# A change to a kernel

A Trainium2 kernel in raw Bass for eight cores. Each change is traced through the code before it is run; then its result is given, and at the end why.

## The inputs

From the reference program:

~~~python
kernel_name = 'mk_seq_postln_d1_jaxref_1024_2afbf0'
def setup_inputs(seed: int = 0):
    np.random.seed(seed)
    _w = jnp.asarray
    def _L0_attn_setup():
        import jax, jax.numpy as jnp
        import numpy as np
        EPS = 1e-06
        N_HEADS = 16
        def elu_feature_map(x):
            return jax.nn.elu(x) + 1.0
        key = jax.random.key(seed)
        ks = jax.random.split(key, 5)
        B, S, D = (4, 4096, 1024)
        scale = 1.0 / np.sqrt(D)
        x = jax.random.normal(ks[0], (B, S, D), dtype=jnp.float32)
        Wq = jax.random.normal(ks[1], (D, D), dtype=jnp.float32) * scale
        Wk = jax.random.normal(ks[2], (D, D), dtype=jnp.float32) * scale
        Wv = jax.random.normal(ks[3], (D, D), dtype=jnp.float32) * scale
        Wo = jax.random.normal(ks[4], (D, D), dtype=jnp.float32) * scale
        return {'x': x, 'Wq': Wq, 'Wk': Wk, 'Wv': Wv, 'Wo': Wo}
    _L0_attn_in = _L0_attn_setup()
    def _L0_ffn_setup():
        import jax, jax.numpy as jnp
        import numpy as np
        DIM = 1024
        HIDDEN = 3072
        SCALE = 1.0 / 127.0
        def _dequant(w_int, dtype):
            return w_int.astype(dtype) * jnp.asarray(SCALE, dtype)
        key = jax.random.key(seed)
        k_x, k_g, k_u, k_d = jax.random.split(key, 4)
        x = jax.random.normal(k_x, (4, 2048, DIM), dtype=jnp.float32)
        w_gate = jax.random.randint(k_g, (HIDDEN, DIM), -127, 128, dtype=jnp.int32)
        w_up = jax.random.randint(k_u, (HIDDEN, DIM), -127, 128, dtype=jnp.int32)
        w_down = jax.random.randint(k_d, (DIM, HIDDEN), -127, 128, dtype=jnp.int32)
        return {'x': x, 'w_gate': w_gate, 'w_up': w_up, 'w_down': w_down}
    _L0_ffn_in = _L0_ffn_setup()
    _d = {
        "L0_attn_x": _L0_attn_in["x"],
        "L0_attn_Wq": _L0_attn_in["Wq"],
        "L0_attn_Wk": _L0_attn_in["Wk"],
        "L0_attn_Wv": _L0_attn_in["Wv"],
        "L0_attn_Wo": _L0_attn_in["Wo"],
        "L0_ffn_w_gate": _L0_ffn_in["w_gate"],
        "L0_ffn_w_up": _L0_ffn_in["w_up"],
        "L0_ffn_w_down": _L0_ffn_in["w_down"],
    }
    _x0 = _d["L0_attn_x"]
    _d["L0_attn_x"] = jax.random.normal(jax.random.fold_in(jax.random.key(seed), 1), (16, 2048, 1024), dtype=_x0.dtype)
    del _x0
    return _d
~~~

## The kernel

This version passes the check below. Parts that the changes do not touch are left out, as marked.

~~~python
import contextlib
import numpy as np
import concourse.bass as bass
import concourse.mybir as mybir
from concourse.bass_utils import run_bass_kernel_spmd
F32 = mybir.dt.float32
BF16 = mybir.dt.bfloat16
I32 = mybir.dt.int32
AF = mybir.ActivationFunctionType
ALU = mybir.AluOpType
NCORES = 8
SEQ = 2048
NSEQ = 2
D = 1024
NJ = 8
# ... lines 16 to 18 left out
NM = 24
TOKENS = NSEQ * SEQ
TILE = 512
NT = TOKENS // TILE
TPS = SEQ // TILE
CPT = TILE // 128
NCH = SEQ // 128
NP = NJ // 2
INV127 = 1.0 / 127.0
EPS_ATTN = 1e-6
EPS_LN = 1e-5
SB0 = 2176
NLN = 6
NSTG = 3
# ... lines 33 to 38 stand in the diff
        o += [("K", t, c) for c in range(CPT)]
    for t in (0, 1):
        o += [("V", t, c) for c in range(CPT)]
    for t in (0, 1):
        o += [("Q", t, p) for p in range(NP)]
    for t in range(2, NT):
# ... lines 45 to 70 stand in the diff
    return o
def bank_places():
    place, used, last = {}, [0] * 4, -1
    wide = False
    for n, g in enumerate(tensor_order()):
        if g == ("A", 1, 0):
# ... lines 77 to 84 left out
def ln_places():
    place, slot = {}, {}
    free = list(range(NLN))
    for g in tensor_order():
        if g[0] in "OD":
            place[g] = len(place)
            if g[0] == "O":
                slot[g[1:]] = free.pop(0)
            else:
                free.append(slot[g[1:]])
    return place, slot
def build_program():
    nc = bass.Bass("TRN2", target_bir_lowering=False,
                   detect_race_conditions=False, dynamic_dma_scratch_size=2048)
    x_hbm = nc.dram_tensor("x", [TOKENS, D], F32, kind="ExternalInput")
    xt_hbm = nc.dram_tensor("xt", [NT, 128, NJ * TILE], F32, kind="ExternalInput")
    w_imgs = {n: nc.dram_tensor(n, [128, NJ * D], F32, kind="ExternalInput")
              for n in ("wq", "wk", "wv", "wo")}
    wi_imgs = {n: nc.dram_tensor(n, [NM, 128, D], I32, kind="ExternalInput")
               for n in ("wgi", "wui", "wdi")}
    out_hbm = nc.dram_tensor("out", [TOKENS, D], F32, kind="ExternalOutput")
    scr_gu = nc.dram_tensor("scr_gu", [NM, 128, 2 * D], BF16)
    scr_q = nc.dram_tensor("scr_q", [TPS, 128, NJ * TILE], BF16)
    place = bank_places()
    kq_no = kq_places()
    ln_no, ln_slot = ln_places()
    with contextlib.ExitStack() as ctx:
        E = ctx.enter_context
        def at(name, kb, shape, dtype):
# ... lines 114 to 119 stand in the diff
        wk = at("wk_sb", 64, [128, NJ, D], BF16)
        wv = at("wv_sb", 80, [128, NJ, D], BF16)
        wq = at("wq_sb", 96, [128, NJ, D], BF16)
        wd = at("wd_sb", 64, [128, NM, D], BF16)
        wo = at("wo_sb", 112, [128, NJ, D], BF16)
        wgu = at("wgu", 112, [128, 4, 2 * D], BF16)
        xT = at("xT", 128, [128, 3, NJ, TILE], BF16)
        h_fm = at("h_fm", 128, [128, NM, TILE], BF16)
        xt_stage = at("xt_stage", 152, [128, 2, D], F32)
        x_f32 = at("x_f32", 152, [128, 2, D], F32)
        v_tm = at("v_tm", 160, [128, 4, D], BF16)
        ln1T = at("ln1T", 160, [128, NJ, TILE], BF16)
        q_stage = at("q_stage", 168, [128, NP, 2, TILE], BF16)
        outb = at("outb", 168, [128, 2, D], F32)
        wst = at("wst", 176, [128, NSTG, D], F32)
        wbf = at("wbf", 188, [128, NSTG, D], BF16)
        texp = at("texp", 194, [128, 3, D], BF16)
        z_f32 = at("z_f32", 200, [128, D], F32)
        zbd = at("zbd", 204, [128, NSEQ, NJ, 128], BF16)
        kvt_bd = at("kvt_bd", 208, [128, NJ, 128], BF16)
        ksum = at("ksum", 210, [128, D], F32)
        ksum_bf = at("ksum_bf", 214, [128, D], BF16)
        silu_b = at("silu_b", 218, [128, 2, TILE], BF16)
        stats = at("stats", 220, [128, 4, 16], F32)
        consts = at("consts", 220.5, [128, 4], F32)
        ones = at("ones", 220.625, [128, HD], BF16)
        ln1_bf = [at(f"ln1_bf{i}", kb, [128, D], BF16)
                  for i, kb in enumerate((210, 212, 214, 216, 188, 190))]
        a_mat = (a_mat0, a_mat1)
        wst_i = wst[:].bitcast(I32)
        ps = [E(nc.psum_tensor(f"ps{i}", [128, D], F32)) for i in range(4)]
        def S(name):
            return E(nc.semaphore(name))
        pair_done = [S(f"pair_done{i}") for i in range(4)]
        pair_free = [S(f"pair_free{i}") for i in range(4)]
        pe_kv = S("pe_kv")
        dve_const, dve_xt, dve_w, dve_min = S("dve_const"), S("dve_xt"), S("dve_w"), S("dve_min")
        dve_kvt, dve_zbd, dve_rz = S("dve_kvt"), S("dve_zbd"), S("dve_rz")
        dve_bn, dve_var, dve_ln = S("dve_bn"), S("dve_var"), S("dve_ln")
# ... lines 159 to 164 stand in the diff
        d_wbf = [S(f"d_wbf{i}") for i in range(NSTG)]
        d_qst = [S(f"d_qst{i}") for i in range(NP)]
        d_ql = S("d_ql")
        d_x = [S(f"d_x{i}") for i in range(2)]
        d_lt = [S(f"d_lt{i}") for i in range(2)]
        d_out = [S(f"d_out{i}") for i in range(2)]
        d_gu = [S(f"d_gu{i}") for i in range(4)]
        def done(kind, t, i):
            p, n = place[kind, t, i]
            return pair_done[p], n + 1
        def freed(kind, t, i):
            p, n = place[kind, t, i]
            return pair_free[p], n + 1
# ... lines 178 to 196 stand in the diff
            def job(n):
                r = n % NSTG
# ... lines 199 to 204 stand in the diff
                    else:
                        if n < JOB_WD:
                            m, gi = divmod(n - JOB_GU, 2)
                            src = wi_imgs[("wgi", "wui")[gi]][m]
                        else:
                            src = wi_imgs["wdi"][n - JOB_WD]
                        e.dma_start(wst_i[:, r, :], src).then_inc(d_wst[r], 16)
                k = n - NSTG - JOB_GU
                if 0 <= k < 2 * NM:
                    m, gi = divmod(k, 2)
                    e.wait_ge(pool_w, JOB_GU + k + 1)
                    e.dma_start(scr_gu[m, :, gi * D:(gi + 1) * D], wbf[:, k % NSTG, :]
                                ).then_inc(d_wbf[k % NSTG], 16)
            def store_q(t, p):
                e.wait_ge(*freed("Q", t, p))
                e.dma_start(scr_q[t - TPS, :, p * D:(p + 1) * D],
                            q_stage[:, p, :, :].rearrange("p a b -> p (a b)")
                            ).then_inc(d_qst[p], 16)
            def load_q(t):
                e.wait_ge(*done("O", t - TPS, 3))
                for p in range(NP):
                    e.wait_ge(d_qst[p], 16 * (t - TPS + 1))
                e.dma_start(q_fm[:, t - TPS, :, :].rearrange("p a b -> p (a b)"),
                            scr_q[t - TPS]).then_inc(d_ql, 16)
            def load_x(t, c):
                n = 2 * t + c // 2
                if n:
                    pt, pc = (t, c - 2) if c >= 2 else (t - 1, c + 2)
                    e.wait_ge(dve_ln, ln_no["O", pt, pc] + 1)
                else:
                    e.wait_ge(dve_xt, 4 * NT)
                tok0 = t * TILE + c * 128
                e.dma_start(x_f32[:, c % 2, :], x_hbm[tok0:tok0 + 128, :]).then_inc(d_x[c % 2], 16)
            def transpose_ln1(t, c):
                n = 2 * t + c // 2
                e.wait_ge(dve_ln, ln_no["O", t, c] + 1)
                if t:
                    e.wait_ge(*done("G", t - 1, NM - 1))
# ... lines 243 to 248 left out
            def load_slab(t, m):
                if t == 0:
                    for k in (2 * m, 2 * m + 1):
                        e.wait_ge(d_wbf[k % NSTG], 16 * (k // NSTG + 1))
                if t or m >= 4:
                    e.wait_ge(*(done("G", t, m - 4) if m >= 4 else done("G", t - 1, NM - 4 + m)))
                else:
                    e.wait_ge(*done("A", 1, NJ - 1))
                e.dma_start(wgu[:, m % 4, :], scr_gu[m]).then_inc(d_gu[m % 4], 16)
            def store_out(t, c):
                e.wait_ge(dve_ln, ln_no["D", t, c] + 1)
                tok0 = t * TILE + c * 128
                e.dma_start(out_hbm[tok0:tok0 + 128, :], outb[:, c % 2, :]).then_inc(d_out[c % 2], 16)
            for s in range(4):
                load_xt(0, s)
                load_w(2 * s)
                load_w(2 * s + 1)
            for s in range(4):
# ... lines 267 to 321 stand in the diff
                for m in range(NM):
                    if m + 4 < NM:
                        load_slab(t, m + 4)
                    if t == 0 and n < JOB_WD + NM:
                        job(n)
                        n += 1
                    if t and m == 0:
                        store_out(t - 1, 2)
                    if t and m == 2:
                        store_out(t - 1, 3)
                    if t + 1 < NT and m in (3, 4):
                        load_x(t + 1, m - 3)
                    if m == 10 and TPS <= t + 2 < NT:
                        load_q(t + 2)
# ... lines 336 to 344 stand in the diff
                    transpose_ln1(t + 1, 2)
                    transpose_ln1(t + 1, 3)
                else:
                    for c in range(CPT):
                        store_out(t, c)
            e.wait_ge(d_out[0], 16 * 2 * NT)
            e.wait_ge(d_out[1], 16 * 2 * NT)
        def tensor_program(e):
            def claim(kind, t, i):
                p, n = place[kind, t, i]
                if n:
                    e.wait_ge(pair_free[p], n)
                if p == 3 and (kind, t, i) != ("K", 0, 3):
                    e.wait_ge(dve_kvt, 4)
                return ps[p], pair_done[p]
# ... lines 360 to 365 stand in the diff
                                      w[:, j, hl * 512:(hl + 1) * 512],
# ... lines 367 to 388 stand in the diff
                mm.then_inc(sem, 1)
            def kv(t, c):
                n = CPT * t + c
                e.wait_ge(*freed("K", t, c))
                e.wait_ge(*freed("V", t, c))
                if n == 0:
                    e.wait_ge(*freed("K", 0, 3))
                elif n == NCH:
                    e.wait_ge(dve_kvt, 2)
                for i in range(NJ):
                    mm = e.matmul(kv_ps[:, i * 128:(i + 1) * 128],
                                  v_tm[:, n % 4, i * 128:(i + 1) * 128],
                                  k_tm[:, n % 8, i * 128:(i + 1) * 128],
                                  start=(n % NCH == 0 and i % 4 == 0), stop=(n % NCH == NCH - 1),
                                  skip_group_check=True)
                mm.then_inc(pe_kv, 1)
            def s_group(s):
                out, sem = claim("S", s, 0)
                e.wait_ge(pool_ksb, s + 1)
                e.wait_ge(dve_const, 1)
                for i in range(NJ):
                    mm = e.matmul(out[:, i * HD:(i + 1) * HD], ksum_bf[:, i * 128:(i + 1) * 128],
                                  ones[:], start=True, stop=True)
                mm.then_inc(sem, 1)
            def a_group(s, i):
                out, sem = claim("A", s, i)
                e.wait_ge(dve_kvt, 2 * (s + 1))
                e.wait_ge(pool_w, NJ)
                for hl in range(2):
                    mm = e.matmul(out[:, hl * 512:(hl + 1) * 512], kvt_bd[:, i, :],
                                  wo[:, i, hl * 512:(hl + 1) * 512], start=True, stop=True)
                mm.then_inc(sem, 1)
            def z_group(t, p):
                s = t // TPS
                out, sem = claim("Z", t, p)
                if t < TPS:
                    e.wait_ge(*freed("Q", t, p))
                else:
                    e.wait_ge(d_ql, 16 * (t - TPS + 1))
                e.wait_ge(dve_zbd, 2 * (s + 1))
                for hl in range(2):
                    i = 2 * p + hl
                    mm = e.matmul(out[:, hl * 512:(hl + 1) * 512], zbd[:, s, i, :],
                                  q_fm[:, t % TPS, i, :], start=True, stop=True)
                mm.then_inc(sem, 1)
            def o_group(t, c):
                s = t // TPS
                out, sem = claim("O", t, c)
                e.wait_ge(pool_q, NP * (t + 1))
                e.wait_ge(*freed("A", s, NJ - 1))
                e.wait_ge(*freed("A", s, NJ - 2))
                for i in range(NJ):
                    for hl in range(2):
                        mm = e.matmul(out[:, hl * 512:(hl + 1) * 512],
                                      q_fm[:, t % TPS, i, c * 128:(c + 1) * 128],
                                      a_mat[s][:, i, hl * 512:(hl + 1) * 512],
                                      start=(i == 0), stop=(i == NJ - 1))
                mm.then_inc(sem, 1)
            def gu_group(t, m):
                out, sem = claim("G", t, m)
# ... lines 449 to 453 left out
                    for j in range(NJ):
                        mm = e.matmul(out[:, gi * 512:(gi + 1) * 512],
                                      wgu[:, m % 4, gi * D + j * 128:gi * D + (j + 1) * 128],
                                      ln1T[:, j, :], start=(j == 0), stop=(j == NJ - 1))
# ... lines 458 to 468 stand in the diff
                                      wd[:, m, hl * 512:(hl + 1) * 512],
                                      start=(m == 0), stop=(m == NM - 1))
# ... lines 471 to 480 stand in the diff
                                      xT[:, 0, j, c * 128:(c + 1) * 128],
                                      wk[:, j, hl * 512:(hl + 1) * 512],
                                      start=(j == 0), stop=(j == NJ - 1))
                    if j == NJ - 1:
                        mm.then_inc(pair_done[c], 1)
            for c in range(CPT):
                k_group(1, c)
            for c in range(CPT):
                v_group(0, c)
                if c:
                    kv(0, c - 1)
            for c in range(CPT):
                v_group(1, c)
                if c:
                    kv(1, c - 1)
                else:
                    kv(0, 3)
            for p in range(NP):
                q_group(0, p)
                if p == 0:
                    kv(1, 3)
            for p in range(NP):
                q_group(1, p)
# ... lines 504 to 547 stand in the diff
                    gu_group(t, m)
# ... lines 549 to 556 stand in the diff
                    o_group(t + 1, 3)
                    d_group(t, 2)
                    d_group(t, 3)
                else:
                    for c in range(CPT):
# ... lines 562 to 573 stand in the diff
                              w_stage[:, n % 8, :]).then_inc(dve_w, 1)
            def elu_fin(kind, t, i, out):
                n = kq_no[kind, t, i]
                p, u = place[kind, t, i]
# ... lines 578 to 582 left out
            def k_fin(t, c):
                n = CPT * t + c
# ... lines 585 to 587 left out
                elu_fin("K", t, c, k_tm[:, n % 8, :])
            def q_fin(t, p):
                if t < TPS:
                    out = q_fm[:, t, 2 * p:2 * p + 2, :]
                else:
                    out = q_stage[:, p, :, :]
                    if t > TPS:
                        e.wait_ge(d_qst[p], 16 * (t - TPS))
                elu_fin("Q", t, p, out.rearrange("p a b -> p (a b)"))
            def kvt_fin(s):
                e.wait_ge(pe_kv, NCH * (s + 1))
                if s:
                    e.wait_ge(*done("A", 0, NJ - 1))
# ... lines 601 to 605 left out
            def zbd_fin(s):
                p, u = place["S", s, 0]
                e.wait_ge(pair_done[p], u + 1)
                for b in range(2):
                    hs = slice(64 * b, 64 * b + 64)
                    cp = e.tensor_copy(zbd[hs, s, :, hs],
                                       ps[p][hs, 0:512].rearrange("p (i d) -> p i d", i=NJ))
                    cp.then_inc(dve_zbd, 1)
                e.wait_ge(dve_zbd, 2 * (s + 1))
                e.nop().then_inc(pair_free[p], 1)
            def recip(t, p, k):
                if k == 0:
                    e.wait_ge(*freed("Z", t, p))
# ... lines 619 to 631 left out
            def out_fin(t, c):
                p, u = place["O", t, c]
                x = x_f32[:, c % 2, :]
                e.wait_ge(d_x[c % 2], 16 * (2 * t + c // 2 + 1))
                e.wait_ge(pair_done[p], u + 1)
                e.scalar_tensor_tensor(x, ps[p][:], 1.0, x, ALU.mult, ALU.add
                                       ).then_inc(pair_free[p], 1)
                e.wait_ge(pair_free[p], u + 1)
                if t == 0 and c == 2:
                    e.wait_ge(*done("S", 1, 0))
                elif t == 0 and c == 0:
                    e.wait_ge(pool_ksb, 2)
                layer_norm(ln_no["O", t, c], x, ln1_bf[ln_slot[t, c]][:])
            def down_fin(t, c):
# ... lines 646 to 650 left out
                else:
                    for r in range(NP):
                        e.wait_ge(d_qst[r], 16 * TPS)
# ... lines 654 to 658 left out
            def h_fin(t, m):
                p, u = place["G", t, m]
                e.wait_ge(act_silu, NM * t + m + 1)
# ... lines 662 to 670 left out
            for s in range(4):
                cast_xt(0, s)
                cast_w(2 * s)
            for c in range(CPT):
                k_fin(0, c)
                cast_xt(1, c)
            for c in range(CPT):
                k_fin(1, c)
                cast_w(8 + 2 * c)
            for n in range(16, 24, 2):
                cast_w(n)
            for s in range(4):
# ... lines 683 to 718 stand in the diff
                    h_fin(t, m)
                    if t + 1 < NT:
                        for m0, p in Z_AT.items():
# ... lines 722 to 729 stand in the diff
                    out_fin(t + 1, 3)
                    down_fin(t, 2)
                    down_fin(t, 3)
                else:
                    for c in range(CPT):
                        down_fin(t, c)
        def scalar_program(e):
            def cast_w(n):
                e.wait_ge(d_w[n % 8], 16 * (n // 8 + 1))
                e.activation((wk, wv, wq)[n // 8][:, n % 8, :], w_stage[:, n % 8, :],
                             AF.Copy).then_inc(act_w, 1)
            def expo(kind, t, i):
                n = kq_no[kind, t, i]
                p, u = place[kind, t, i]
                e.wait_ge(pair_done[p], u + 1)
                if n >= 3:
                    before = [g for g, k in kq_no.items() if k == n - 3][0]
                    e.wait_ge(*freed(*before))
                e.activation(texp[:, n % 3, :], ps[p][:], AF.Exp).then_inc(act_exp, 1)
            def v_fin(t, c):
                n = CPT * t + c
                p, u = place["V", t, c]
# ... lines 752 to 755 left out
            def a_fin(s, i):
                p, u = place["A", s, i]
                e.wait_ge(pair_done[p], u + 1)
# ... lines 759 to 764 stand in the diff
                e.wait_ge(pair_done[p], u + 1)
                n = NP * t + i
                if n:
# ... lines 768 to 770 left out
            def silu(t, m):
                n = NM * t + m
                p, u = place["G", t, m]
                e.wait_ge(pair_done[p], u + 1)
                if n >= 2:
                    e.wait_ge(*(freed("G", t, m - 2) if m >= 2 else freed("G", t - 1, NM - 2 + m)))
# ... lines 777 to 780 left out
            for c in range(CPT):
                expo("K", 0, c)
            for c in range(CPT):
                expo("K", 1, c)
                cast_w(9 + 2 * c)
            for c in range(CPT):
                v_fin(0, c)
                cast_w(17 + 2 * c)
            for c in range(CPT):
                v_fin(1, c)
            for t in (0, 1):
                for p in range(NP):
                    expo("Q", t, p)
            for t in range(2, NT):
                if t == TPS:
                    e.wait_ge(dve_const, 1)
# ... lines 797 to 818 stand in the diff
            for t in range(NT):
                for m in range(NM):
                    silu(t, m)
                    if t + 1 < NT and m in Z_AT:
                        z_fin(t + 1, Z_AT[m])
        def gpsimd_program(e):
            def add_k(t, c):
                n = CPT * t + c
                e.wait_ge(*freed("K", t, c))
# ... lines 828 to 835 left out
            def ksum_fin(s):
                e.wait_ge(pool_ks, NCH * (s + 1))
                if s:
                    e.wait_ge(*done("S", 0, 0))
# ... lines 840 to 846 stand in the diff
                    k = n - JOB_GU
                    if k >= NSTG:
                        e.wait_ge(d_wbf[k % NSTG], 16 * (k // NSTG))
                    e.tensor_copy(wbf[:, k % NSTG, :], wst_i[:, r, :]).then_inc(pool_w, 1)
                else:
                    m = n - JOB_WD
                    if m == 0:
                        e.wait_ge(*done("K", NT - 1, 3))
                    elif m == 8:
                        e.wait_ge(*done("V", NT - 1, 3))
                    elif m == 16:
                        e.wait_ge(*done("Q", NT - 1, 3))
                    e.tensor_copy(wd[:, m, :], wst_i[:, r, :]).then_inc(pool_w, 1)
            def scale_q(t, p):
                n = NP * t + p
                e.wait_ge(dve_rz, 4 * (n + 1))
                qp = q_fm[:, t % TPS, 2 * p:2 * p + 2, :].rearrange("p a b -> p (a b)")
                e.tensor_tensor(qp, qp, z_f32[:], ALU.mult).then_inc(pool_q, 1)
            def rstd(kind, t, c):
                n = ln_no[kind, t, c]
                st = stats[:, n % 4, :]
                e.wait_ge(dve_var, n + 1)
                e.tensor_tensor(st[:, 15:16], st[:, 14:15], consts[:, 1:2], ALU.pow
                                ).then_inc(pool_rstd, 1)
# ... lines 871 to 901 stand in the diff
                if t + 1 < NT:
                    for p in range(NP):
                        if t == 0:
                            for k in range(5):
                                if n < JOB_WD + NM:
# ... lines 907 to 914 stand in the diff
                    rstd("O", t + 1, 3)
                    rstd("D", t, 2)
                    rstd("D", t, 3)
                else:
                    for c in range(CPT):
                        rstd("D", t, c)
# ... lines 921 to 930 left out
def kernel(L0_attn_x, L0_attn_Wq, L0_attn_Wk, L0_attn_Wv, L0_attn_Wo,
# ... lines 932 to 940 left out
    imgs = {
# ... lines 942 to 945 left out
        "wgi": np.ascontiguousarray(
            wg.T.reshape(NJ, 128, NM, 128).transpose(2, 1, 0, 3).reshape(NM, 128, D)),
        "wui": np.ascontiguousarray(
            wu.T.reshape(NJ, 128, NM, 128).transpose(2, 1, 0, 3).reshape(NM, 128, D)),
        "wdi": np.ascontiguousarray(wd.T.reshape(NM, 128, D)),
# ... lines 951 to 953 left out
    for c in range(NCORES):
        xc = X[NSEQ * c:NSEQ * (c + 1)].reshape(TOKENS, D)
        im = {"x": np.ascontiguousarray(xc),
              "xt": np.ascontiguousarray(
                  xc.reshape(NT, TILE, NJ, 128).transpose(0, 3, 2, 1)
                  .reshape(NT, 128, NJ * TILE))}
# ... lines 960 to 967 left out
~~~

## The check

Each version is built for the chip and then run in the instruction-level simulator with its race detector on. The run must end, and the outputs must be finite and agree with the reference within bounds. A version can fail by a data race, a semaphore race, a deadlock, NaN or inf, wrong values, a read of memory that it has not written, or a refusal by the build. The simulator fills memory that was never written with NaN and refuses most reads of bytes that still belong to an earlier tile.

## Change 1, to the kernel above

~~~diff
--- before.py
+++ after.py
@@ -33,6 +33,8 @@
 Z_AT = {1: 0, 6: 1, 11: 2, 16: 3}
 JOB_GU = NJ
 JOB_WD = NJ + 2 * NM
+def jobs_in(t):
+    return {2: 9, 3: 9, 4: 10, 5: 6, 6: 6, 7: 7}[t]
 def tensor_order():
     o = []
     for t in (0, 1):
@@ -45,26 +47,30 @@
         for c in range(CPT):
             o.append(("K", t, c))
             if t == TPS:
-                if c == 0:
-                    o.append(("S", 0, 0))
-                o += [("A", 0, 2 * c), ("A", 0, 2 * c + 1)]
+                o.append(("A", 0, c))
         for c in range(CPT):
             o.append(("V", t, c))
             if t >= TPS and c == 0:
                 o.append(("Z", 0, t - TPS))
-        if t < NT - 2:
-            o += [("Q", t, p) for p in range(NP)]
-    o += [("Q", 6, 0), ("Q", 6, 1), ("A", 1, 0), ("A", 1, 1), ("O", 0, 0), ("A", 1, 2),
-          ("A", 1, 3), ("Q", 6, 2), ("A", 1, 4), ("A", 1, 5), ("O", 0, 1), ("A", 1, 6),
-          ("A", 1, 7), ("Q", 6, 3), ("S", 1, 0), ("O", 0, 2), ("Q", 7, 0), ("O", 0, 3),
-          ("Q", 7, 1), ("Q", 7, 2), ("Q", 7, 3)]
+        if t <= TPS:
+            for p in range(NP):
+                o.append(("Q", t, p))
+                if t == TPS - 1 and p == 2:
+                    o.append(("S", 0, 0))
+                if t == TPS:
+                    o.append(("A", 0, 4 + p))
+    o += [("Q", 5, 0), ("Q", 5, 1), ("A", 1, 0), ("Q", 5, 2), ("A", 1, 1), ("Q", 5, 3),
+          ("S", 1, 0), ("A", 1, 2), ("Q", 6, 0), ("A", 1, 3), ("O", 0, 0), ("A", 1, 4),
+          ("Q", 6, 1), ("A", 1, 5), ("O", 0, 1), ("A", 1, 6), ("Q", 6, 2), ("A", 1, 7),
+          ("O", 0, 2), ("Q", 6, 3), ("O", 0, 3)]
+    o += [("Q", 7, p) for p in range(NP)]
     for t in range(NT):
         for m in range(NM):
             o.append(("G", t, m))
             if t + 1 < NT and m in Z_AT:
                 o.append(("Z", t + 1, Z_AT[m]))
         if t + 1 < NT:
-            o += [("D", t, 0), ("O", t + 1, 0), ("O", t + 1, 1), ("D", t, 1),
+            o += [("O", t + 1, 0), ("D", t, 0), ("O", t + 1, 1), ("D", t, 1),
                   ("O", t + 1, 2), ("O", t + 1, 3), ("D", t, 2), ("D", t, 3)]
         else:
             o += [("D", t, c) for c in range(CPT)]
@@ -114,6 +120,7 @@
             return nc.alloc_sbuf_tensor_at(name, shape, dtype, offset=SB0 + int(kb * 1024))
         w_stage = at("w_stage", 0, [128, 8, D], F32)
         q_fm = at("q_fm", 0, [128, TPS, NJ, TILE], BF16)
+        xt_early = at("xt_early", 32, [128, 4, D], F32)
         a_mat0 = at("a_mat0", 32, [128, NJ, D], BF16)
         k_tm = at("k_tm", 48, [128, 8, D], BF16)
         a_mat1 = at("a_mat1", 48, [128, NJ, D], BF16)
@@ -159,6 +166,7 @@
         act_w, act_exp, act_silu = S("act_w"), S("act_exp"), S("act_silu")
         pool_ks, pool_ksb, pool_w = S("pool_ks"), S("pool_ksb"), S("pool_w")
         pool_q, pool_rstd = S("pool_q"), S("pool_rstd")
+        d_xe = [S(f"d_xe{i}") for i in range(4)]
         d_xt = [S(f"d_xt{i}") for i in range(2)]
         d_w = [S(f"d_w{i}") for i in range(8)]
         d_wst = [S(f"d_wst{i}") for i in range(NSTG)]
@@ -178,19 +186,29 @@
         def bank_pair(kind, t, i):
             return ps[place[kind, t, i][0]]
         kv_ps = ps[3]
+        def xt_place(t, s):
+            if t in (0, 2, 3):
+                return xt_early[:, s, :], d_xe[s], 16 * (1, 0, 2, 3)[t]
+            if t == 1 and s >= 2:
+                return wst[:, s - 2, :], d_wst[s - 2], 16
+            return xt_stage[:, s % 2, :], d_xt[s % 2], 16 * (1 if t == 1 else 2 * (t - TPS) + s // 2 + 2)
+        def wst_loads(n):
+            return n // NSTG + 1 + (1 if n % NSTG < 2 else 0)
+        def w_cast(n):
+            return (dve_w if n % 2 == 0 else act_w), n // 2 + 1
         def sync_program(e):
             def load_xt(t, s):
-                n = 4 * t + s
-                if n >= 2:
-                    e.wait_ge(dve_xt, n - 1)
-                e.dma_start(xt_stage[:, n % 2, :], xt_hbm[t, :, s * D:(s + 1) * D]
-                            ).then_inc(d_xt[n % 2], 16)
+                buf, sem, value = xt_place(t, s)
+                if t in (2, 3):
+                    e.wait_ge(dve_xt, (1 if t == 2 else 9) + s)
+                elif t == TPS and s < 2:
+                    e.wait_ge(dve_xt, 4 + s + 1)
+                elif t >= TPS:
+                    e.wait_ge(dve_xt, 4 * t + s - 1)
+                e.dma_start(buf, xt_hbm[t, :, s * D:(s + 1) * D]).then_inc(sem, 16)
             def load_w(n):
                 if n >= 8:
-                    if n % 2 == 0:
-                        e.wait_ge(dve_w, n // 2 - 3)
-                    else:
-                        e.wait_ge(act_w, n // 2 - 3)
+                    e.wait_ge(*w_cast(n - 8))
                 img = w_imgs[("wk", "wv", "wq")[n // 8]]
                 e.dma_start(w_stage[:, n % 8, :], img[:, (n % 8) * D:(n % 8 + 1) * D]
                             ).then_inc(d_w[n % 8], 16)
@@ -199,6 +217,8 @@
                 if n < JOB_WD + NM:
                     if n >= NSTG:
                         e.wait_ge(pool_w, n - NSTG + 1)
+                    elif n < 2:
+                        e.wait_ge(dve_xt, 7 + n)
                     if n < JOB_GU:
                         e.dma_start(wst[:, r, :], w_imgs["wo"][:, n * D:(n + 1) * D]
                                     ).then_inc(d_wst[r], 16)
@@ -267,55 +287,61 @@
                 load_xt(1, s)
             for n in range(8, 24):
                 load_w(n)
-            load_xt(2, 0)
-            load_xt(2, 1)
+            for s in range(4):
+                load_xt(2, s)
             for n in range(3):
-                job(n)
-            load_xt(2, 2)
-            load_xt(2, 3)
-            for n in range(3, 12):
                 job(n)
             for s in range(4):
                 load_xt(3, s)
-            n = 12
-            for t in range(2, NT - 2):
-                for c in range(CPT):
-                    load_xt(t + 2, c)
-                    if t > TPS:
-                        store_q(t - 1, c)
-                    for k in range(3):
-                        if n < JOB_WD + NSTG:
-                            job(n)
-                            n += 1
-            for c in range(NP):
-                store_q(5, c)
+            load_xt(4, 0)
+            load_xt(4, 1)
+            for n in range(3, 9):
+                job(n)
+            n = 9
+            for t in range(2, NT):
+                if t <= 5:
+                    load_xt(t + 2, 2)
+                    load_xt(t + 2, 3)
+                for k in range(3):
+                    job(n + k)
+                if t <= TPS:
+                    load_xt(t + 3, 0)
+                    load_xt(t + 3, 1)
+                elif t == TPS + 1:
+                    for p in range(NP):
+                        store_q(TPS, p)
+                for k in range(3, jobs_in(t)):
+                    job(n + k)
+                n += jobs_in(t)
             load_x(0, 0)
             load_x(0, 1)
-            job(59)
-            job(60)
+            for n in range(JOB_WD, JOB_WD + 3):
+                job(n)
+            for p in range(NP):
+                job(JOB_WD + 3 + p)
+                store_q(5, p)
+            job(63)
+            job(64)
+            for m in range(2):
+                load_slab(0, m)
             store_q(6, 0)
-            job(61)
-            store_q(6, 1)
-            job(62)
-            job(63)
-            store_q(6, 2)
+            job(65)
             transpose_ln1(0, 0)
             load_x(0, 2)
-            job(64)
-            job(65)
-            for m in range(4):
+            store_q(6, 1)
+            for m in range(2, 4):
                 load_slab(0, m)
-            store_q(6, 3)
+            job(66)
             transpose_ln1(0, 1)
             load_x(0, 3)
-            job(66)
+            store_q(6, 2)
             job(67)
             transpose_ln1(0, 2)
-            store_q(7, 0)
+            store_q(6, 3)
             job(68)
             transpose_ln1(0, 3)
             job(69)
-            for p in range(1, NP):
+            for p in range(NP):
                 store_q(7, p)
             n = 70
             for t in range(NT):
@@ -336,9 +362,9 @@
                 if t + 1 < NT:
                     for m in range(4):
                         load_slab(t + 1, m)
-                    store_out(t, 0)
                     transpose_ln1(t + 1, 0)
                     load_x(t + 1, 2)
+                    store_out(t, 0)
                     transpose_ln1(t + 1, 1)
                     load_x(t + 1, 3)
                     store_out(t, 1)
@@ -360,6 +386,10 @@
             def project(kind, t, c, w):
                 out, sem = claim(kind, t, c)
                 for j in range(NJ):
+                    if kind == "K" and c == 0 and j % 2 == 0:
+                        e.wait_ge(dve_xt, 4 * t + j // 2 + 1)
+                    if kind == "V" and t == 0 and c == 0:
+                        e.wait_ge(*w_cast(8 + j))
                     for hl in range(2):
                         mm = e.matmul(out[:, hl * 512:(hl + 1) * 512],
                                       xT[:, t % 3, j, c * 128:(c + 1) * 128],
@@ -367,22 +397,16 @@
                                       start=(j == 0), stop=(j == NJ - 1))
                 mm.then_inc(sem, 1)
             def k_group(t, c):
-                if c == 0:
-                    e.wait_ge(dve_xt, 4 * (t + 1))
                 project("K", t, c, wk)
             def v_group(t, c):
-                if t == 0 and c == 0:
-                    e.wait_ge(dve_w, 8)
-                    e.wait_ge(act_w, 8)
                 project("V", t, c, wv)
             def q_group(t, p):
-                if t == 0 and p == 0:
-                    e.wait_ge(dve_w, 12)
-                    e.wait_ge(act_w, 12)
                 out, sem = claim("Q", t, p)
                 for hl in range(2):
                     i = 2 * p + hl
                     for j in range(NJ):
+                        if t == 0 and p == 0 and hl == 0:
+                            e.wait_ge(*w_cast(16 + j))
                         mm = e.matmul(out[:, hl * 512:(hl + 1) * 512],
                                       wq[:, j, i * 128:(i + 1) * 128], xT[:, t % 3, j, :],
                                       start=(j == 0), stop=(j == NJ - 1))
@@ -458,11 +482,11 @@
                 mm.then_inc(sem, 1)
             def d_group(t, c):
                 out, sem = claim("D", t, c)
-                if c == 0:
-                    for m in range(NM - 4, NM):
-                        e.wait_ge(*freed("G", t, m))
+                if t == 0 and c == 0:
                     e.wait_ge(pool_w, JOB_WD + NM)
                 for m in range(NM):
+                    if c == 0 and m >= NM - 4:
+                        e.wait_ge(*freed("G", t, m))
                     for hl in range(2):
                         mm = e.matmul(out[:, hl * 512:(hl + 1) * 512],
                                       h_fm[:, m, c * 128:(c + 1) * 128],
@@ -471,10 +495,7 @@
                 mm.then_inc(sem, 1)
             for j in range(NJ):
                 e.wait_ge(dve_xt, j // 2 + 1)
-                if j % 2 == 0:
-                    e.wait_ge(dve_w, j // 2 + 1)
-                else:
-                    e.wait_ge(act_w, j // 2 + 1)
+                e.wait_ge(*w_cast(j))
                 for c in range(CPT):
                     for hl in range(2):
                         mm = e.matmul(ps[c][:, hl * 512:(hl + 1) * 512],
@@ -504,44 +525,48 @@
             for t in range(2, NT):
                 for c in range(CPT):
                     k_group(t, c)
-                    if t == NT - 1 and c == 0:
+                    if t > TPS + 1 and c == 0:
                         kv(t - 1, 3)
                     if t == TPS:
-                        if c == 0:
-                            s_group(0)
-                        a_group(0, 2 * c)
-                        a_group(0, 2 * c + 1)
+                        a_group(0, c)
                 for c in range(CPT):
                     v_group(t, c)
                     if c:
                         kv(t, c - 1)
                     elif t >= TPS:
                         z_group(0, t - TPS)
-                if t < NT - 2:
+                if t <= TPS:
                     for p in range(NP):
                         q_group(t, p)
                         if p == 0:
                             kv(t, 3)
+                        if t == TPS - 1 and p == 2:
+                            s_group(0)
+                        if t == TPS:
+                            a_group(0, 4 + p)
+            q_group(5, 0)
+            kv(7, 3)
+            q_group(5, 1)
+            a_group(1, 0)
+            q_group(5, 2)
+            a_group(1, 1)
+            q_group(5, 3)
+            s_group(1)
+            a_group(1, 2)
             q_group(6, 0)
-            kv(7, 3)
+            a_group(1, 3)
+            o_group(0, 0)
+            a_group(1, 4)
             q_group(6, 1)
-            a_group(1, 0)
-            a_group(1, 1)
-            o_group(0, 0)
-            a_group(1, 2)
-            a_group(1, 3)
-            q_group(6, 2)
-            a_group(1, 4)
             a_group(1, 5)
             o_group(0, 1)
             a_group(1, 6)
+            q_group(6, 2)
             a_group(1, 7)
+            o_group(0, 2)
             q_group(6, 3)
-            s_group(1)
-            o_group(0, 2)
-            q_group(7, 0)
             o_group(0, 3)
-            for p in range(1, NP):
+            for p in range(NP):
                 q_group(7, p)
             for t in range(NT):
                 for m in range(NM):
@@ -549,8 +574,8 @@
                     if t + 1 < NT and m in Z_AT:
                         z_group(t + 1, Z_AT[m])
                 if t + 1 < NT:
+                    o_group(t + 1, 0)
                     d_group(t, 0)
-                    o_group(t + 1, 0)
                     o_group(t + 1, 1)
                     d_group(t, 1)
                     o_group(t + 1, 2)
@@ -562,12 +587,12 @@
                         d_group(t, c)
         def vector_program(e):
             def cast_xt(t, s):
-                n = 4 * t + s
-                e.wait_ge(d_xt[n % 2], 16 * (n // 2 + 1))
+                buf, sem, value = xt_place(t, s)
+                e.wait_ge(sem, value)
                 if t >= 3:
                     e.wait_ge(*done("Q", t - 3, 3))
                 e.tensor_copy(xT[:, t % 3, 2 * s:2 * s + 2, :].rearrange("p a b -> p (a b)"),
-                              xt_stage[:, n % 2, :]).then_inc(dve_xt, 1)
+                              buf).then_inc(dve_xt, 1)
             def cast_w(n):
                 e.wait_ge(d_w[n % 8], 16 * (n // 8 + 1))
                 e.tensor_copy((wk, wv, wq)[n // 8][:, n % 8, :],
@@ -683,36 +708,40 @@
                 cast_xt(2, s)
             for p in range(NP):
                 q_fin(0, p)
+            for s in range(4):
+                cast_xt(3, s)
             for p in range(NP):
                 q_fin(1, p)
-                cast_xt(3, p)
+            cast_xt(4, 0)
+            cast_xt(4, 1)
             for t in range(2, NT):
                 for c in range(CPT):
                     k_fin(t, c)
-                    if t + 2 < NT:
-                        cast_xt(t + 2, c)
-                    if t == TPS and c == 0:
-                        zbd_fin(0)
+                if t + 2 < NT:
+                    cast_xt(t + 2, 2)
+                    cast_xt(t + 2, 3)
                 if t >= TPS:
                     for k in range(4):
                         recip(0, t - TPS, k)
-                if t < NT - 2:
+                if t <= TPS:
                     for p in range(NP):
                         q_fin(t, p)
                         if t == TPS - 1 and p == 1:
                             kvt_fin(0)
-            q_fin(6, 0)
+                    if t == TPS - 1:
+                        zbd_fin(0)
+                    cast_xt(t + 3, 0)
+                    cast_xt(t + 3, 1)
+            q_fin(5, 0)
             kvt_fin(1)
-            q_fin(6, 1)
-            out_fin(0, 0)
-            q_fin(6, 2)
-            out_fin(0, 1)
-            q_fin(6, 3)
+            q_fin(5, 1)
+            q_fin(5, 2)
+            q_fin(5, 3)
             zbd_fin(1)
-            out_fin(0, 2)
-            q_fin(7, 0)
-            out_fin(0, 3)
-            for p in range(1, NP):
+            for c in range(CPT):
+                q_fin(6, c)
+                out_fin(0, c)
+            for p in range(NP):
                 q_fin(7, p)
             for t in range(NT):
                 for m in range(NM):
@@ -722,8 +751,8 @@
                             if 1 <= m - m0 <= 4:
                                 recip(t + 1, p, m - m0 - 1)
                 if t + 1 < NT:
+                    out_fin(t + 1, 0)
                     down_fin(t, 0)
-                    out_fin(t + 1, 0)
                     out_fin(t + 1, 1)
                     down_fin(t, 1)
                     out_fin(t + 1, 2)
@@ -759,6 +788,8 @@
                 if s:
                     e.wait_ge(pe_kv, 2 * NCH)
                     e.wait_ge(pool_ks, 2 * NCH)
+                elif i == 0:
+                    e.wait_ge(dve_xt, 4 * TPS)
                 e.activation(a_mat[s][:, i, :], ps[p][:], AF.Copy).then_inc(pair_free[p], 1)
             def z_fin(t, i):
                 p, u = place["Z", t, i]
@@ -797,22 +828,31 @@
                 for c in range(CPT):
                     expo("K", t, c)
                     if t == TPS:
-                        a_fin(0, 2 * c)
-                        a_fin(0, 2 * c + 1)
+                        a_fin(0, c)
                 for c in range(CPT):
                     v_fin(t, c)
                     if t >= TPS and c == 0:
                         z_fin(0, t - TPS)
-                if t < NT - 2:
+                if t <= TPS:
                     for p in range(NP):
                         expo("Q", t, p)
+                        if t == TPS:
+                            a_fin(0, 4 + p)
+            expo("Q", 5, 0)
+            expo("Q", 5, 1)
+            a_fin(1, 0)
+            expo("Q", 5, 2)
+            a_fin(1, 1)
+            expo("Q", 5, 3)
+            a_fin(1, 2)
             expo("Q", 6, 0)
+            a_fin(1, 3)
+            a_fin(1, 4)
             expo("Q", 6, 1)
-            for i in range(4):
-                a_fin(1, i)
+            a_fin(1, 5)
+            a_fin(1, 6)
             expo("Q", 6, 2)
-            for i in range(4, NJ):
-                a_fin(1, i)
+            a_fin(1, 7)
             expo("Q", 6, 3)
             for p in range(NP):
                 expo("Q", 7, p)
@@ -840,7 +880,7 @@
                 e.tensor_copy(ksum_bf[:], ksum[:]).then_inc(pool_ksb, 1)
             def cast_job(n):
                 r = n % NSTG
-                e.wait_ge(d_wst[r], 16 * (n // NSTG + 1))
+                e.wait_ge(d_wst[r], 16 * wst_loads(n))
                 if n < JOB_GU:
                     e.tensor_copy(wo[:, n, :], wst[:, r, :]).then_inc(pool_w, 1)
                 elif n < JOB_WD:
@@ -871,31 +911,30 @@
             for t in (0, 1):
                 for c in range(CPT):
                     add_k(t, c)
-            for n in range(12):
+            for n in range(9):
                 cast_job(n)
-            n = 12
+            n = 9
             for t in range(2, NT):
                 for c in range(CPT):
                     add_k(t, c)
                     if c == CPT - 1 and t % TPS == TPS - 1:
                         ksum_fin(t // TPS)
-                    for k in range(3):
-                        if n < JOB_WD:
-                            cast_job(n)
-                            n += 1
+                    if c < 3:
+                        cast_job(n)
+                        n += 1
+                for k in range(3, jobs_in(t)):
+                    cast_job(n)
+                    n += 1
                 if t >= TPS:
                     scale_q(0, t - TPS)
-            for n in range(JOB_WD, JOB_WD + 4):
+            for n in range(JOB_WD, JOB_WD + 8):
                 cast_job(n)
             rstd("O", 0, 0)
-            for n in range(JOB_WD + 4, JOB_WD + 7):
-                cast_job(n)
+            cast_job(JOB_WD + 8)
             rstd("O", 0, 1)
-            for n in range(JOB_WD + 7, JOB_WD + 9):
-                cast_job(n)
+            cast_job(JOB_WD + 9)
             rstd("O", 0, 2)
-            for n in range(JOB_WD + 9, JOB_WD + 11):
-                cast_job(n)
+            cast_job(JOB_WD + 10)
             rstd("O", 0, 3)
             n = JOB_WD + 11
             for t in range(NT):
@@ -907,8 +946,8 @@
                                     cast_job(n)
                                     n += 1
                         scale_q(t + 1, p)
+                    rstd("O", t + 1, 0)
                     rstd("D", t, 0)
-                    rstd("O", t + 1, 0)
                     rstd("O", t + 1, 1)
                     rstd("D", t, 1)
                     rstd("O", t + 1, 2)
~~~

### Trace

1. Hunks in order.
- `jobs_in` is new. `tensor_order` moves S(0), A(0,*), Q(5..7,*), A(1,*), O(0,*), and puts O(t+1,0) before D(t,0).
- `xt_early` (32 KB, 16 KB long) and the four semaphores `d_xe` are new.
- `xt_place`, `wst_loads`, `w_cast` are new; `load_xt` and `job` use new waits.
- The sync sequence is reordered, and `store_out(t,0)` comes later.
- Tensor: waits move into `project`, `q_group`, `d_group`; group order changes.
- Vector, scalar and pool follow the new order. `a_fin` gains a wait, and `cast_job` waits on `wst_loads`.

2. Space. `xt_early` is 4*1024*4 = 16384 bytes at 32..48 KB. `w_stage` and `q_fm` end at 32, and `k_tm` starts at 48. It overlaps only `a_mat0`. Total growth is none.

3. `xt_early` contents. Vector cast counts are (0,s) 1..4, (1,s) 5..8, (2,s) 9..12, (3,s) 13..16. `load_xt(2,s)` waits `dve_xt` 1+s, the cast of (0,s). `load_xt(3,s)` waits 9+s, the cast of (2,s). Values `16 * (1,0,2,3)[t]` are 16, 32, 48. Does `a_fin(0,0)` overwrite an unread slot? It waits `dve_xt, 4 * TPS` = 16, the cast of (3,3), and later `a_fin` follow on the same queue. Closed.

4. Tile 1 in `wst`. (1,2) and (1,3) land in `wst` 0 and 1 on `d_wst` at 16. `job(0)` and `job(1)` wait `dve_xt` 7 and 8, exactly those casts. `wst_loads` gives n=0: 2, 1: 2, 2: 1, 3: 3. Slot 0 has received tile, job 0, job 3 = 48. `job(3)` waits `pool_w` 1, so no two loads on one semaphore are in flight. Closed.

5. `xt_stage`. (1,0), (1,1) give 16. (4,0) waits `dve_xt` 5 and expects 32; (4,2) waits 17, the cast of (4,0), and expects 48; (5,0) waits 19, the cast of (4,2), and expects 64. The vector order is (4,0),(4,1), then t=2: (4,2),(4,3),(5,0),(5,1), up to t=5: (7,2),(7,3), total 32. `load_x(0,0)` waits 32 before reusing these bytes. Closed.

6. xT slots. `cast_xt(t,s)` waits done Q(t-3,3). At vector t=4 (7,0) waits Q(4,3), already consumed by `q_fin(4,3)`; (6,0) needs Q(3,3) and comes after `q_fin(3,*)`. Q(5), Q(6), Q(7) read slots 2, 0, 1, which no tile 8 overwrites. `h_fm` covers xT, but G follows Q(7,3) on PE. K(t,0) waits 4t+1..4t+4 chunk by chunk, and other c follow it. Closed.

7. Weights. `w_cast(8)` is `dve_w` 5, `w_cast(9)` is `act_w` 5; each caster issues even or odd n in ascending order. `load_w(8)` waits `dve_w` 1 as before. V(0,0) waits all eight wv chunks, Q(0,0) in hl=0 all eight wq chunks. `q_fin(0,0)` overwrites `w_stage` after done Q(0,0), hence after act_w 12 and dve_w 12. Closed.

8. Jobs. 9+9+10+6+6+7 = 47, so n runs 9..55 in both sync and pool. Sync then issues 56..58, 59..62, 63, 64, 65, 66, 67, 68, 69, then 70. Pool casts 56..63, 64, 65, 66, then 67. At t=2 sync `job(11)` waits `pool_w` 9, and pool has cast 0..8. Then `load_xt(5,0)` waits 19, after `k_fin(2,3)`; pool's casts 9..11 need only jobs already issued. At t=4 `load_xt(7,0)` waits 27, cast (6,2), whose load waited 25, cast (6,0) at the end of vector t=3. No cycle.

9. S(0) in t=3. `ksum_fin(0)` follows pool's `add_k(3,3)` and casts 18..20, whose jobs precede the waits of `load_xt(6,*)`. `zbd_fin(0)` comes after `q_fin(3,3)` on vector; Q(3,3) is the next group after S(0), so with several bank pairs in turn it needs no free of S(0). The allocation loop (lines 77 to 84) is left out, so exact pairs are not computed.

10. kv order. The condition `t > TPS + 1 and c == 0` issues kv(5,3) at t=6 and kv(6,3) at t=7; t≤4 has it in the Q loop; kv(7,3) follows Q(5,0). All 32 occur in order. kv(5,3) reads v slot 3 and k slot 7; V(6,0) and K(6,0) use slot 0. `kvt_fin(1)` waits `pe_kv` 32 after `q_fin(5,0)`; A(1,0) comes after. Closed.

11. Tail order. `tensor_order` and the program agree entry by entry: Q50, Q51, A10, Q52, A11, Q53, S1, A12, Q60, A13, O00, A14, Q61, A15, O01, A16, Q62, A17, O02, Q63, O03. Scalar and vector orders are subsequences. Could `load_slab(0,0)` block sync for ever on done A(1,7)? Its predecessors need `q_fin(6,0)` and (6,1), which need `store_q(5,p)`, issued earlier; `out_fin(0,0)` and (0,1) need `load_x(0,0)`, (0,1), and rstd after casts 63 and 64, whose jobs are issued before the slab. A(1,7) precedes O(0,2), so it cannot need `load_x(0,2)`. `wgu` covers `wo`, whose last reader is A(1,7).

12. After the slab: `transpose_ln1(0,2)` needs rstd after cast 65, job 65 issued. `transpose_ln1(0,3)` needs cast 66, job 66 issued. `load_x(0,3)` comes before it. `q_fin(7,p)` waits `d_qst` 48 from `store_q(6,p)`, all issued before `store_q(7,p)`. Store_q(4,p) at t=5 serves `q_fin(5,p)`, which waits 16. Closed.

13. FFN. `d_group` now reads h_fm 0..19 before waiting freed G(t,20..23). Is `h_fin(t,19)` ordered? O(t+1,0) and D(t,0) are claimed first; if four pairs turn, G(t,23) claimed G(t,19)'s pair, and O and D claim those of G(t,20), G(t,21). VectorE is strict FIFO by the Trainium skill's ScalarE/VectorE queue statement in "PSUM — Partial Sum Buffer". The exact choice of pair rests on the omitted loop, so this is the least visible closing. `pool_w` 80 was awaited at t=0 and is monotone.

14. Norm order. `ln_places` sees O(1,0) pop slot 4, D(0,0) free 0, O(1,1) pop 5, then 0 and 1; next round free is [2,3]. It never empties. Vector and pool both run O, D, O, D, O, O, D, D. O(1,0) needs `pool_q` 8; recip for p=3 runs at m=17..20, casts 67..79 precede the last scale, jobs end at m=9. `store_out(t,0)` is issued before `down_fin(t,2)` needs it. Slot 4 lies on `wbf`, whose stores were awaited by `load_slab(0,22)` and (0,23). Closed.

15. Weighing. No printed line leaves a wait unmet or an access unordered. The riskiest new access is `a_mat0` written over `xt_early`, closed by `e.wait_ge(dve_xt, 4 * TPS)`; next is the late G wait in `d_group`, dependent on pair rotation. The forecast is a pass, with the left-out bank allocation as the residual doubt.

Verdict before the run: it passes the check (chance of passing: 85 in 100).

### Result

The version passed the check. It also gave the right result on a Trainium2 chip.

## Why change 1 passed

A near version deadlocked:

~~~text
DeadlockException: Deadlock detected!
simulate(): machine quiescent with 5 timeline(s) still parked — deadlock:
  Core 0: PL waits for SP, SP waits for PL.
  Core 0: PL is stuck at I-12292 (EventSemaphore, just before kernel.py:897): d_wst2 (Sem143) is 288 and must be >= 304. SP I-394 (DMACopy, kernel.py:231) would add 16, but comes 1 instruction after I-393, where SP is stuck; 6 more instructions would add to it.
  Core 0: SP is stuck at I-393 (EventSemaphore, just before kernel.py:231): pool_w (Sem124) is 56 and must be >= 57. PL I-12294 (TensorCopy, kernel.py:897) would add 1, but comes 2 instructions after I-12292, where PL is stuck; 23 more instructions would add to it.
[cut]
~~~

From that version to this one:

~~~diff
--- before.py
+++ after.py
@@ -316,6 +316,8 @@
             load_x(0, 0)
             load_x(0, 1)
+            for n in range(JOB_WD, JOB_WD + 3):
+                job(n)
             for p in range(NP):
-                job(56 + 3 + p)
+                job(JOB_WD + 3 + p)
                 store_q(5, p)
             job(63)
~~~

The easiest place to break was the hand-over from the counted loops to the fixed tail of SP. `jobs_in` adds up to 9+9+10+6+6+7 = 47, so after jobs 0 to 8 the loop issues 9 to 55 and ends at `JOB_WD` = 56. The tail must therefore supply 56, 57 and 58 before its next jobs. The lines `for n in range(JOB_WD, JOB_WD + 3):` and `job(n)` do so.

The near version lacks them and goes straight to job 59. `job(59)` waits `pool_w` for 59 - 3 + 1 = 57, which is SP stuck at I-393 with `pool_w` at 56. Pool has cast 0 to 55, and its cast 56 uses slot 2 and waits 16 * (56 // 3 + 1) = 304. This is PL stuck at I-12292 with `d_wst2` at 288. The next load on that semaphore, SP I-394, stands behind SP's own wait.

With the two lines present, `job(56)` waits only for `pool_w` 54, which casts 0 to 53 supply, and its load brings `d_wst[2]` to 304. Cast 56 then runs and releases job 59. Jobs 56 to 58 also issue the last three stores to `scr_gu`, k = 45 to 47.

The rule comes from the code and the message: each cast needs the load of its own job number, and each load may run at most `NSTG` jobs ahead.

The trace in hindsight. The forecast was right. Step 8 decided it: it recounted 47 jobs, "n runs 9..55 in both sync and pool", then "Sync then issues 56..58, 59..62", which is the exact point where the near version broke. It did not single out that join, and step 15 named `a_mat0` over `xt_early` as the riskiest access; its closing wait holds. One sentence of step 14, "It never empties", is false as written: after O(1,3) takes slot 1 the list `free` is empty until D(0,2) gives back slot 2. What holds is that no `free.pop(0)` meets an empty list. Steps 9 and 13 rested on bank rotation in left-out lines of `bank_places`. The pass shows no fault from them in the simulator's run, and the chip result was right separately, but neither run shows the pair numbers.

To carry over. When a loop of numbered staging jobs is re-split between a counted loop and a hand-written tail, sum the counts and check that producer and consumer each issue every number once in order, especially at the join, since a skipped load leaves the consumer's wait and the producer's slot wait blocking each other.
